# A change to a kernel

A Trainium2 kernel in raw Bass. Each change is traced through the code before it is run; then its result is given, and at the end why.

## The inputs

From the reference program:

~~~python
kernel_name = 'mk_macaron_d1_jaxref_r4_0ed17a'
~~~

The reference program's inputs, by name, type and shape:

~~~text
L0_attn_x: float32 [4, 1024, 512]
L0_attn_W_in: float32 [2048, 512]
L0_attn_conv_w: float32 [1024, 4]
L0_attn_conv_b: float32 [1024]
L0_attn_Wx: float32 [160, 1024]
L0_attn_dt_ln_w: float32 [128]
L0_attn_b_ln_w: float32 [16]
L0_attn_c_ln_w: float32 [16]
L0_attn_Wdt: float32 [1024, 128]
L0_attn_dt_bias: float32 [1024]
L0_attn_A: float32 [1024, 16]
L0_attn_D: float32 [1024]
L0_attn_Wout: float32 [512, 1024]
L0_ffn_gate_w: float32 [1408, 512]
L0_ffn_up_w: float32 [1408, 512]
L0_ffn_down_w: float32 [512, 1408]
L0_ffn_gate_s: float32 [1408]
L0_ffn_up_s: float32 [1408]
L0_ffn_down_s: float32 [512]
~~~

## The kernel

This version passes the check below. Parts that the changes do not touch are left out, as marked.

~~~python
from contextlib import ExitStack
import numpy as np
import concourse.bass as bass
from concourse import mybir
P = 128
TC = 512
NCH = 8
H = 512
NI = 8
N = 16
J = 11
R = 128
HALO = 3
SLOTS = 3
DWELL = 12.0
ISSUE, LAND = 0.42, 2.5
LATE = {"pe": 0.3, "act": 0.08, "dve": 0.08, "pool": 0.1}
SLACK = 0.3
PEF = 1.0
LAG = 3
CUT = 2
OPENING = (("ffn1", 0), ("prep_in", 0), ("dt0", 0), ("dt1", 0), ("gates", 0), ("dt2", 0), ("dt3", 0))
ROUND = (("ffn1",0),("dt1",1),("post",LAG),("dt2",1),("prep_in",0),("dt3",1),("ffn2",LAG),("dt0",0))
NT = 2
RANK = {"z": {}, "l": dict(pe=0, act=0, dve=0, pool=0, slack=SLACK), "c": dict(act=1, dve=1, pool=1, slack=SLACK),
        "m": dict(pe=1, act=1, dve=1, pool=1, slack=SLACK), "d": dict(act=2, dve=2, pool=2, slack=SLACK),
        "t": dict(pe=0, dve=3, act=3), "s": dict(act=4, dve=4, pool=4)}
GU, DN, WIN, WO = 0, 2 * J, 3 * J, 3 * J + 16
NPIECE = 3 * J + 16 + 8
EPS = 1e-5
F32 = mybir.dt.float32
F32R = mybir.dt.float32r
ALU = mybir.AluOpType
ACT = mybir.ActivationFunctionType
C_GS, C_US, C_DS, C_CW, C_CB, C_DTB, C_D, C_A = 0, 11, 22, 26, 58, 66, 74, 82
C_TLN = 210
NCONST = 211
class Counter:
    def __init__(self, handle):
        self.handle = handle
        self.n = 0
        self.own = None
    def up(self, by):
        self.n += by
        return (self, self.n)
def span(eng, n, block):
    if eng == "pe":
        return PEF * (0.107 if block else max(n / 2400.0, 0.107))
    if eng == "act":
        return 0.22 + n / 1200.0
    if eng == "dve":
        return 0.14 + n / 960.0
    return 0.13 + n / 455.0
class Thread:
    def __init__(self, rank, streams, counter, name, engines):
        self.rank = rank
        self.streams = streams
        self.c = {e: counter(f"{name}_{e}") for e in engines}
        for e in engines:
            self.c[e].own = e
    def put(self, eng, key, waits, fn, sem, time, table=None):
        waits = [w for w in waits if w is not None]
        self.streams.setdefault((eng, key), (self.rank, []))[1].append((waits, fn, sem, time, table))
    def op(self, eng, fn, *waits, n=TC, table=None):
        done = self.c[eng].up(1)
        self.put(eng, id(self), waits, fn, (self.c[eng], 1), span(eng, n, False), table)
        return done
    def matmul(self, fn, *waits, n=TC, block=False, last=False):
        done = self.c["pe"].up(1) if last else None
        self.put("pe", id(self), waits, fn, (self.c["pe"], 1) if last else None, span("pe", n, block))
        return done
    def dma(self, counter, out, in_, *waits):
        done = counter.up(16)
        size = 4
        for d in out.shape:
            size *= d
        self.put("sp", id(counter), waits, lambda e: e.dma_start(out, in_), (counter, 16), size / 370e3)
        return done
def merge(streams, start, begun=None):
# ... lines 80 to 89 left out
    while left:
        best = None
        for eng, those in by_engine.items():
            free = clock.get(eng, 0.0)
            for rank, k in those:
# ... lines 95 to 106 left out
                else:
# ... lines 108 to 111 left out
                    if best is None or cost < best[0]:
                        best = (cost, at, eng, k)
        assert best is not None, "the streams wait for each other"
        _, at, eng, k = best
        waits, fn, sem, time, tab = streams[k][1][heads[k]]
        heads[k] += 1
        left -= 1
        order.setdefault(eng, []).append((waits, fn, sem, at))
        if eng == "sp":
            clock[eng] = at + ISSUE
            dma[0] = max(dma[0], at + ISSUE) + time
            end = max(dma[0], at) + LAND
        else:
            if eng == "act" and tab:
# ... lines 126 to 128 left out
                table[0] = tab
            end = at + time
            clock[eng] = end
            end += LATE[eng]
        if sem is not None:
            c, by = sem
            c_now = reach.get((c, "now"), start.get(c, 0)) + by
# ... lines 136 to 139 left out
def play(eng, items, passed):
    for waits, fn, sem, _ in items:
        for counter, value in waits:
            if passed.get(counter, 0) < value:
                passed[counter] = value
                eng.wait_ge(counter.handle, value)
        ins = fn(eng)
        if sem is not None:
            ins.then_inc(sem[0].handle, sem[1])
def macaron(nc, x_in, wp_in, wx_in, wdt_in, const_in, lnw_in, ds_in, ident_in, out):
    ctx = ExitStack()
    with ctx:
        def sb(name, shape, dt=F32):
            return ctx.enter_context(nc.sbuf_tensor(name, shape, dt))
        counters = []
        def counter(name):
            counters.append(Counter(ctx.enter_context(nc.semaphore(name))))
            return counters[-1]
        def dram(name, shape, dt=F32):
            return nc.dram_tensor(name, shape, dt).ap()
# ... lines 160 to 164 left out
        sg_d = dram("sg_d", [NCH, NI, P, TC])
        dl_d = dram("dl_d", [NCH, NI, P, TC])
        du_d = dram("du_d", [NCH, NI, P, TC])
        b_d = dram("b_d", [NCH, N, TC])
        y_d = dram("y_d", [NCH * TC, NI * P])
        wring = sb("wring", [P, SLOTS, 2, 512], F32R)
        wxs = sb("wxs", [P, 2, NI, R + 2 * N], F32R)
        wdts = sb("wdts", [P, 2, NI * P], F32R)
        xnb = sb("xnb", [P, 4, H])
        xT = sb("xT", [P, 2, 4, TC], F32R)
        act = sb("act", [P, 2, J, TC], F32R)
        th = sb("th", [P, 2, TC])
        aa = sb("aa", [P, 3, TC])
        hd = sb("hd", [P, 3, TC])
        tb = sb("tb", [P, 8, TC])
        tsT = sb("tsT", [P, 2, TC], F32R)
        ssb = sb("ssb", [P, 4, R + 2 * N])
        ssq = sb("ssq", [P, 4, 3])
        rr = sb("rr", [P, 4, 3])
        bn = sb("bn", [P, 4, 32])
        bT = sb("bT", [P, P])
        st = sb("st", [P, 4, 6])
        mv = sb("mv", [P, 4, 2])
        ve = sb("ve", [P, 4])
        rs = sb("rs", [P, 4])
        nb = sb("nb", [P, 4])
        mhalf = sb("mhalf", [P, 12])
        hsave = sb("hsave", [P, NI, 4])
        cst = sb("cst", [P, NCONST])
        csh = sb("csh", [P, 11 + 11 + 4 + 40])
        lnw = sb("lnw", [P, 2 * N])
        ident = sb("ident", [P, P])
        losum = sb("losum", [P, WIN])
        lored = sb("lored", [P, 4])
        flag = sb("flag", [1, 1])
        spx = sb("spx", [P, 2, TC])
        spe = sb("spe", [P, 2, TC])
        spw = sb("spw", [P, 2, TC])
        dls = sb("dls", [P, 4, TC])
        dus = sb("dus", [P, 4, TC])
        bring = sb("bring", [P, 2, TC])
# ... lines 206 to 208 left out
        carry = sb("carry", [P, N, NI])
        cT = sb("cT", [P, 4, 4, N])
        pm = [ctx.enter_context(nc.psum_tensor(f"pm{i}", [P, 512], F32)) for i in range(6 - NT)]
        pa = [ctx.enter_context(nc.psum_tensor(f"pa{i}", [P, 512], F32)) for i in range(2)]
        pt = [ctx.enter_context(nc.psum_tensor(f"pt{i}", [P, 512], F32)) for i in range(NT)]
        streams = {}
        ENG = ("act", "dve", "pool", "pe")
        Z = Thread(RANK["z"], streams, counter, "z", ENG)
        M = Thread(RANK["m"], streams, counter, "m", ENG)
        L = Thread(RANK["l"], streams, counter, "l", ENG)
        D = Thread(RANK["d"], streams, counter, "d", ENG)
        S = Thread(RANK["s"], streams, counter, "s", ENG)
        T = Thread(RANK["t"], streams, counter, "t", ENG)
        C = Thread(RANK["c"], streams, counter, "c", ENG)
        threads = (Z, M, L, D, S, T, C)
        def ld(name, n=1):
            return [counter(f"{name}{i}") for i in range(n)]
        l_const, l_w, l_wst = ld("l_const"), ld("l_w", SLOTS), ld("l_wst", 4)
        l_xn, l_x, st_x, st_xn = ld("l_xn")[0], ld("l_x")[0], ld("st_x")[0], ld("st_xn")[0]
        st_u, st_g, st_dl, l_u = ld("st_u", 2), ld("st_g", 2), ld("st_dl")[0], ld("l_u", 5)
        st_b, l_y, l_g = ld("st_b")[0], ld("l_y", 2), ld("l_g", 6)
        l_dl, l_du, l_b, st_y = ld("l_dl", 4), ld("l_du", 4), ld("l_b", 2), ld("st_y", 2)
        l_ud, st_du = ld("l_ud")[0], ld("st_du")[0]
        stores = []
        def col(i, n=1):
            return cst[:, i:i + n]
        H_GS, H_US, H_DS, H_CW, H_CB = 0, 11, 22, 26, 58
        hc = lambda i: csh[:, i:i + 1]
        c0 = l_const[0]
        for dst, src in ((cst[:, :], const_in), (ident[:, :], ident_in),
                         (lnw[:, :], lnw_in.broadcast_to([P, 2 * N])), (dsb[:, :], ds_in.broadcast_to([P, H]))):
            t_const = Z.dma(c0, dst, src)
        t_half = Z.op("pool", lambda e: e.memset(mhalf[:, :], -0.5))
        t_bn0 = Z.op("pool", lambda e: e.memset(bn[:, :, :], 0.0))
        t_h1 = Z.op("dve", lambda e: e.tensor_scalar(csh[:, 0:11], col(C_GS, 11), 0.5, None, ALU.mult), t_const)
        Z.op("dve", lambda e: e.tensor_tensor(csh[:, 11:22], csh[:, 0:11], col(C_US, 11), ALU.mult), t_h1)
        t_dsb = Z.op("dve", lambda e: e.tensor_scalar(dsb[:, :], dsb[:, :], 0.5, None, ALU.mult))
        t_csh = Z.op("dve", lambda e: e.tensor_scalar(csh[:, 22:66], col(C_DS, 44), 0.5, None, ALU.mult))
        def stats(tt, t_x):
            t = L.op("dve", lambda e: e.bn_stats(st[:, tt, :], tb[:, 4 + tt, :]), t_x)
            return L.op("dve", lambda e: e.bn_aggr(mv[:, tt, :], st[:, tt, :]), t, n=16)
        def normalise(free, ln_out, s, c, t_mv):
            t = L.op("dve", lambda e: e.tensor_scalar(ve[:, :], mv[:, :, 1], EPS, None, ALU.add), t_mv, n=16)
            t = L.op("pool", lambda e: e.tensor_tensor(rs[:, :], ve[:, :], mhalf[:, 0:4], ALU.pow), t, t_half, n=900)
            t = L.op("dve", lambda e: e.scalar_tensor_tensor(
                nb[:, :], mv[:, :, 0], -1.0, rs[:, :], ALU.mult, ALU.mult), t, n=4)
            for tt in range(4):
                t_xn = L.op("act", lambda e, tt=tt: e.activation(
                    tb[:, tt, :], tb[:, 4 + tt, :], ACT.Identity, bias=nb[:, tt:tt + 1],
                    scale=rs[:, tt:tt + 1]), t, *free.get("tb0", ()))
            dst = xn_d[s][c * TC:(c + 1) * TC, :].rearrange("(t p) h -> p t h", p=P)
            ln_out[s, c] = L.dma(st_xn, dst, tb[:, 0:4, :], t_xn)
# ... lines 261 to 263 left out
        def pre_norm(free, ln_out, c):
            t = M.dma(l_x, tb[:, 4:8, :], x_in[c * TC:(c + 1) * TC, :].rearrange("(t p) h -> p t h", p=P),
                      *free.get("tb4", ()))
            for tt in range(4):
                t_mv = stats(tt, t)
            free["tb4"] = ()
            return normalise(free, ln_out, 0, c, t_mv)
        first_free, first_ln = {}, {}
        t_xn0 = pre_norm(first_free, first_ln, 0)
        l_wx, l_wd = ld("l_wx", 2), ld("l_wd")[0]
        def split_small():
            wxv = wxs[:, :, :, :].rearrange("p a k n -> p a (k n)")
# ... lines 276 to 293 left out
        def load_raw(n):
            r = raw_no[0] % 4
            raw_no[0] += 1
            return r, Z.dma(l_raw[r], sbuf[:, 0, r, :], wp_in[n], raw_free[r])
        def stage_checked(n, hi, r, t_raw, waits):
            t_hi = Z.op("act", lambda e: e.activation(hi, sbuf[:, 0, r, :], ACT.Copy), t_raw, *waits)
            raw_free[r] = check_tok[0] = Z.op("dve", lambda e: e.scalar_tensor_tensor(
                sbuf[:, 0, r, :], sbuf[:, 0, r, :], 1.0, hi.bitcast(F32),
                ALU.mult, ALU.not_equal, accum_out=losum[:, n:n + 1]), t_hi)
            t_s = piece_ready[n] = Z.dma(st_p[r], wsp[n, :, 0, :], hi.bitcast(F32), t_hi)
            return t_hi, (t_s, check_tok[0])
        def stage_whole(n, both, r, t_raw, waits):
            t_hi = Z.op("act", lambda e: e.activation(both[:, 0, :], sbuf[:, 0, r, :], ACT.Copy), t_raw, *waits)
            raw_free[r] = t_lo = Z.op("dve", lambda e: e.tensor_tensor(
                both[:, 1, :], sbuf[:, 0, r, :], both[:, 0, :], ALU.subtract), t_hi)
            t_s = piece_ready[n] = Z.dma(st_q[r], wsp[n], both.bitcast(F32), t_lo)
            return t_lo, (t_s,)
        def split_pieces(todo):
            raw = [load_raw(n) for n in todo[0:3]]
            for i, n in enumerate(todo):
                raw += [load_raw(n) for n in todo[i + 3:i + 4]]
                r, t_raw = raw[i]
                _, part_free[r] = stage_whole(n, parts[:, r, :, :].bitcast(F32R), r, t_raw, part_free[r])
        def work_out_flag():
            t = Z.op("dve", lambda e: e.tensor_reduce(lored[:, 0:1], losum[:, :], mybir.AxisListType.X, ALU.add),
                     check_tok[0], n=WIN)
            t = Z.op("dve", lambda e: e.tensor_scalar(lored[:, 1:2], lored[:, 0:1], 0.0, None, ALU.is_gt), t, n=1)
            t_one = Z.op("pool", lambda e: e.memset(lored[:, 2:3], 1.0), n=1)
            t = Z.matmul(lambda e: e.matmul(pt[0][0:1, 0:1], lored[:, 1:2], lored[:, 2:3], start=True, stop=True),
                         t, t_one, n=1, last=True)
            return Z.op("dve", lambda e: e.tensor_copy(flag[:, :], pt[0][0:1, 0:1]), t, n=1)
        begun = {}
        t_small = [None]
        def build(light, first=False):
# ... lines 328 to 359 left out
            def piece(n):
                k = ring_pos[1]
                assert plan[k][0] == n, (k, plan[k], n)
                while ring_pos[0] < min(k + SLOTS, len(plan)):
                    if ring_pos[0] >= SLOTS and ring_pos[0] - SLOTS >= k:
                        break
                    ring_load()
                ring_pos[1] += 1
                return (slot0 + k) % SLOTS, ring_tok[k]
            def release(slot, tok):
                t_slot_free[slot] += (tok,)
            bank_n = [begun.get("bank_n", 0)]
            bank_free = list(begun.get("bank_free", [()] * (6 - NT)))
            def bank():
                b = bank_n[0] % (6 - NT)
                bank_n[0] += 1
                return b, bank_free[b]
            PARTS = ((0, 0), (0, 1), (1, 0))
            HALF = ((0, 0), (0, 1))
            def mm(b, lhs, rhs, nk, n, waits, pairs=PARTS):
                total = len(pairs) * nk
                i = 0
                for pw, px in pairs:
                    for k in range(nk):
                        i += 1
                        f = lambda e, pw=pw, px=px, k=k, first=(i == 1), end=(i == total): e.matmul(
                            pm[b][:, 0:n], lhs(pw, k), rhs(px, k), start=first, stop=end)
                        t = M.matmul(f, *(waits if i == 1 else ()), n=n, last=(i == total))
                return t
            def turn(b, blocks, waits):
                for i, (dst, src) in enumerate(blocks):
                    f = lambda e, dst=dst, src=src: e.matmul(dst, src, ident[:, :], is_transpose=True,
                                                             start=True, stop=True)
                    w = tuple(waits) if i == 0 else ()
                    t = M.matmul(f, *w, block=True, last=(i == len(blocks) - 1))
                return t
            free = {}
            def freed(name):
                return free.get(name, ())
            def split(b_or_src, hi, lo, t_src, hi_eng="act", lo_eng="dve", waits=()):
                t_hi = M.op(hi_eng, lambda e: e.activation(hi, b_or_src, ACT.Copy), t_src, *waits)
                t_lo = M.op(lo_eng, lambda e: e.tensor_tensor(lo, b_or_src, hi, ALU.subtract), t_hi)
                return t_hi, t_lo
            def load_xn(s, c, ready):
                src = xn_d[s][c * TC:(c + 1) * TC, :].rearrange("(t p) h -> p t h", p=P)
                return M.dma(l_xn, xnb[:, :, :], src, *freed("xnb"), *ready)
            def make_xT(t_in, src=xnb):
                toks = []
                for k in range(4):
                    b, w = bank()
                    t = turn(b, [(pm[b][:, t * P:(t + 1) * P], src[:, t, k * P:(k + 1) * P])
                                 for t in range(4)], (t_in, *w))
                    t_hi, t_lo = split(pm[b][:, :], xT[:, 0, k, :], xT[:, 1, k, :], t, waits=freed("xT"))
                    bank_free[b] = (t_hi, t_lo)
                    toks += [t_hi, t_lo]
# ... lines 415 to 422 left out
            free.update(begun.get("free", first_free))
            def tail(nk, first_piece, scale, t_act, x_src, x_dst, s, c, last_out=False):
                if first:
                    t_x = None
                else:
                    t_x = M.dma(l_x, tb[:, 4:8, :], x_src[c * TC:(c + 1) * TC, :].rearrange("(t p) h -> p t h", p=P),
                                *freed("tb4"), *x_ready.get((id(x_src), c), ()))
                one = light and nk == J
                pairs = HALF if one else PARTS
                banks = [bank() for tt in range(4)]
                for k in range(nk):
                    half = k % 2 if one else 0
                    if half == 0:
                        slot, t_w = piece(first_piece + k)
                    for tt in range(4):
                        b, w = banks[tt]
                        for pw, px in pairs:
                            i, end = (pw, px) == (0, 0), (pw, px) == pairs[-1]
                            f = lambda e, b=b, pw=pw + half, px=px, k=k, tt=tt, slot=slot, start=(i and k == 0), stop=(end and k == nk - 1): e.matmul(
                                pm[b][:, :], act[:, px, k, tt * P:(tt + 1) * P], wring[:, slot, pw, :],
                                start=start, stop=stop)
                            ws = ((t_w, *t_act[k]) if i and tt == 0 else ()) + (tuple(w) if i and k == 0 else ())
                            last = end and (tt == 3 or k == nk - 1)
                            t = M.matmul(f, *ws, last=last)
                            if last and k == nk - 1:
                                banks[tt] = (b, t)
                    if half == 1 or not one or k == nk - 1:
                        release(slot, t)
                free["act"] = (t,)
                for tt in range(4):
                    b, t = banks[tt]
                    if scale is None:
                        t_o = M.op("dve", lambda e, b=b, tt=tt: e.tensor_tensor(
                            tb[:, tt, :], pm[b][:, :], dsb[:, :], ALU.mult), t, *freed("tb0"))
                        t_r = M.op("pool", lambda e, tt=tt: e.tensor_tensor(
                            tb[:, 4 + tt, :], tb[:, tt, :], tb[:, 4 + tt, :], ALU.add), t_o, t_x)
                    else:
                        t_r = t_o = M.op("dve", lambda e, b=b, tt=tt: e.scalar_tensor_tensor(
                            tb[:, 4 + tt, :], pm[b][:, :], scale, tb[:, 4 + tt, :], ALU.mult, ALU.add), t, t_x)
                    bank_free[b] = (t_o,)
                    if not last_out:
                        t_mv = stats(tt, t_r)
                if scale is None:
                    free["tb0"] = (t_r,)
                t_s = M.dma(st_x, x_dst[c * TC:(c + 1) * TC, :].rearrange("(t p) h -> p t h", p=P),
                            tb[:, 4:8, :], t_r)
                x_ready[id(x_dst), c] = (t_s,)
                free["tb4"] = (t_s,)
                if last_out:
                    stores.append(t_s)
                else:
                    t_xn = normalise(free, ln_out, s, c, t_mv)
                    if s == 1 and c == 0:
                        first_xn.append(t_xn)
            def ffn(one, c):
                s_in, s_out = (0, 1) if one else (2, None)
                if first:
                    t_xT = make_xT(t_xn0, tb)
                else:
                    t_xT = make_xT(xn_tok.pop((s_in, c)))
                    prefetch()
                a_tok = []
                for j in range(J):
                    r, q = j % 3, j % 2
                    slot, t_w = piece(GU + 2 * j)
                    b, w = bank()
                    t = gemm(b, slot, t_w, w, t_xT, 0 if light else None)
                    t_th = M.op("act", lambda e, b=b, q=q, j=j: e.activation(
                        th[:, q, :], pm[b][:, :], ACT.Tanh, scale=hc(H_GS + j)), t, *freed(("th", q)), table="tanh")
                    t_a = M.op("dve", lambda e, b=b, r=r, q=q: e.scalar_tensor_tensor(
                        aa[:, r, :], th[:, q, :], 1.0, pm[b][:, :], ALU.add, ALU.mult), t_th, *freed(("aa", r)))
                    free["th", q] = (t_a,)
                    bank_free[b] = (t_a,)
                    if not light:
                        slot, t_w = piece(GU + 2 * j + 1)
                    b, w = bank()
                    t = gemm(b, slot, t_w, w, t_xT, 1 if light else None)
                    t_h = M.op("dve", lambda e, b=b, r=r, j=j: e.scalar_tensor_tensor(
                        hd[:, r, :], aa[:, r, :], hc(H_US + j), pm[b][:, :], ALU.mult, ALU.mult),
                        t, t_a, *freed(("hd", r)))
                    bank_free[b] = (t_h,)
                    free["aa", r] = (t_h,)
                    t_hi, t_lo = split(hd[:, r, :], act[:, 0, j, :], act[:, 1, j, :], t_h, lo_eng="pool", waits=freed("act"))
                    free["hd", r] = (t_hi, t_lo)
                    a_tok.append((t_hi, t_lo))
                free["xT"] = (t,)
                if one:
                    tail(J, DN, None, a_tok, x_in, x2_d, 1, c)
                else:
                    tail(J, DN, None, a_tok, x3_d, out, None, c, last_out=True)
            def gemm(b, slot, t_w, w, t_xT, half=None):
                t = mm(b, lambda p, k: wring[:, slot, p if half is None else half, k * P:(k + 1) * P],
                       lambda p, k: xT[:, p, k, :], 4, TC, (t_w, *w, *t_xT), PARTS if half is None else HALF)
                if half != 0:
                    release(slot, t)
                return t
            scan_ready = {}
            post_ready = {}
            halves = {}
            def prep_in(c):
                even = c % 2 == 0
                src, t_in = (tb, first_xn[-1]) if c == 0 else (xnb, xn_tok.pop((1, c)))
                t_xT = make_xT(t_in, src)
                if c + 1 < NCH:
                    pre_norm(free, ln_out, c + 1)
                prefetch(0 if c == 0 else 1)
                u_tok, g_tok = [], []
                for i in range(NI):
                    r = i % 2
                    if c == 0 and light and i == NI - SLOTS + 1:
                        split_pieces(later)
                    slot, t_w = piece(WIN + i)
                    b, w = bank()
                    t = gemm(b, slot, t_w, w, t_xT)
                    cw = lambda k, i=i: hc(H_CW + 4 * i + k)
                    t_c = C.op("act", lambda e, b=b, r=r, i=i, cw=cw: e.activation(
                        aa[:, r, :], pm[b][:, :], ACT.Identity, bias=hc(H_CB + i), scale=cw(3)),
                        t, *freed(("aa", r)))
                    if even:
                        hs_tok[i] = C.op("dve", lambda e, b=b, i=i: e.tensor_copy(
                            hsave[:, i, 0:HALO], pm[b][:, TC - HALO:TC]), t_c, n=1)
                    for k in range(1, 4):
                        t_c = C.op("dve", lambda e, b=b, r=r, k=k, cw=cw: e.scalar_tensor_tensor(
                            aa[:, r, k:TC], pm[b][:, 0:TC - k], cw(3 - k), aa[:, r, k:TC], ALU.mult, ALU.add),
                            t_c)
                        if not even:
                            t_c = C.op("dve", lambda e, i=i, r=r, k=k, cw=cw: e.scalar_tensor_tensor(
                                aa[:, r, 0:k], hsave[:, i, HALO - k:HALO], cw(3 - k), aa[:, r, 0:k],
                                ALU.mult, ALU.add), t_c, hs_tok[i], n=1)
                    t_th = C.op("act", lambda e, b=b, r=r: e.activation(pm[b][:, :], aa[:, r, :], ACT.Tanh),
                                t_c, table="tanh")
                    t_u = C.op("dve", lambda e, b=b, r=r: e.scalar_tensor_tensor(
                        hd[:, r, :], pm[b][:, :], 1.0, aa[:, r, :], ALU.add, ALU.mult), t_th, *freed(("hd", r)))
                    free["aa", r] = (t_u,)
                    bank_free[b] = (t_u,)
                    t_hi = C.op("act", lambda e, r=r, i=i: e.activation(act[:, 0, i, :], hd[:, r, :], ACT.Copy),
                                t_u, *freed("act"))
                    t_lo = C.op("pool", lambda e, r=r, i=i: e.tensor_tensor(
                        act[:, 1, i, :], hd[:, r, :], act[:, 0, i, :], ALU.subtract), t_hi)
                    t_st = C.dma(st_u[r], u_d[c, i], hd[:, r, :], t_u)
                    u_tok.append(t_st)
                    free["hd", r] = (t_hi, t_lo, t_st)
                    if c and i < NI - 2:
                        g_tok.append(gate(c, i, t_xT))
# ... lines 567 to 572 left out
            def gates(c):
                for i in range(NI):
                    post_ready[c][1].append(gate(c, i, xT_tok[c]))
            xT_tok = {}
            def gate(c, i, t_xT):
                slot, t_w = piece(WIN + NI + i)
                b, w = bank()
                t = gemm(b, slot, t_w, w, t_xT)
                t_th = M.op("act", lambda e, b=b: e.activation(th[:, 1, :], pm[b][:, :], ACT.Tanh, scale=0.5),
                            t, *freed(("th", 1)), table="tanh")
                t_g = M.op("dve", lambda e, b=b: e.scalar_tensor_tensor(
                    hd[:, 2, :], th[:, 1, :], 1.0, pm[b][:, :], ALU.add, ALU.mult), t_th, *freed(("hd", 2)))
                free["th", 1] = (t_g,)
                bank_free[b] = (t_g,)
                t_st = M.dma(st_g[1], sg_d[c, i], hd[:, 2, :], t_g)
                free["hd", 2] = (t_st,)
                free["xT"] = (t,)
                return t_st
            def x_proj(c, t_hi, t_lo, late):
                for tt in range(4):
                    b, w = bank()
                    t = mm(b, lambda p, k, tt=tt: act[:, p, k, tt * P:(tt + 1) * P],
                           lambda p, k: wxs[:, p, k, :], NI, R + 2 * N, (*w, t_hi, t_lo, t_small[0]))
                    t_s = M.op("act", lambda e, b=b, tt=tt: e.activation(
                        ssb[:, tt, :], pm[b][:, 0:R + 2 * N], ACT.Copy), t, *freed("ssb"), n=160)
                    t_q = None
                    for a, (lo, hi_) in enumerate(((0, R), (R, R + N), (R + N, R + 2 * N))):
# ... lines 600 to 614 left out
                for tt in range(4):
# ... lines 616 to 620 left out
                    t_ct = L.op("dve", lambda e, tt=tt: e.scalar_tensor_tensor(
                        cT[:, c % 4, tt, :], ssb[:, tt, R + N:R + 2 * N], rr[:, tt, 2:3], lnw[:, N:2 * N],
                        ALU.mult, ALU.mult), *cT_free.get(c % 4, ()), n=N)
                free["rr"] = (t_ct,)
                halves[c] = (t_ct, post_ready[c][0])
                scan_ready[c] = [None] * NI, [None], t_ct
            tsT_tok = {}
            def dt0(c):
                t_ct, u_tok = halves[c]
                b, w = bank()
                t = turn(b, [(pm[b][:, tt * P:(tt + 1) * P], ssb[:, tt, 0:R]) for tt in range(4)],
                         (t_ct, *w))
                free["ssb"] = (t,)
                tsT_tok[c] = split(pm[b][:, :], tsT[:, 0, :], tsT[:, 1, :], t, waits=freed("tsT"))
                bank_free[b] = tsT_tok[c]
                b, w = bank()
                t = turn(b, [(pm[b][:, 0:P], bn[:, :, :].rearrange("p a b -> p (a b)"))], w)
                free["bn"] = (t,)
                t_bt = M.op("act", lambda e, b=b: e.activation(bT[:, :], pm[b][:, 0:P], ACT.Copy),
                            t, *freed("bT"), n=P)
                bank_free[b] = (t_bt,)
                for tt in range(4):
                    t_bs = M.dma(st_b, b_d[c, :, tt * P:(tt + 1) * P], bT[32 * tt:32 * tt + N, :], t_bt)
                free["bT"] = (t_bs,)
                scan_ready[c][1][0] = t_bs
                softplus(c, 0)
            def softplus(c, part):
                u_tok = halves[c][1]
                i0 = 2 * part
                for k in range(2):
# ... lines 651 to 654 left out
                    t_x = M.op("act", lambda e, b=b, k=k, i=i: e.activation(
                        spx[:, k, :], pm[b][:, :], ACT.Identity, bias=col(C_DTB + i)), t, *freed("spX"))
                    bank_free[b] = (t_x,)
                if part == 3:
                    free["tsT"] = (t,)
                n = 2 * TC
                t_e = D.op("act", lambda e: e.activation(spe[:, :, :], spx[:, :, :], ACT.Abs), t_x, *freed("spE"), n=n)
                t_e = D.op("act", lambda e: e.activation(spe[:, :, :], spe[:, :, :], ACT.Exp, scale=-1.0), t_e,
                           n=n, table="tanh")
                t_w = D.op("act", lambda e: e.activation(spw[:, :, :], spe[:, :, :], ACT.Identity, bias=1.0), t_e,
                           *freed("spW"), n=n)
                t_q = D.op("dve", lambda e: e.scalar_tensor_tensor(
                    spw[:, :, :], spw[:, :, :], 1.0, spe[:, :, :], ALU.subtract, ALU.subtract), t_w, n=n)
                t_l = D.op("act", lambda e: e.activation(spe[:, :, :], spe[:, :, :], ACT.Ln, bias=1.0), t_q,
                           n=n, table="ln")
                t_l = D.op("dve", lambda e: e.tensor_tensor(spe[:, :, :], spe[:, :, :], spw[:, :, :], ALU.subtract),
                           t_l, n=n)
                t_u = D.dma(l_ud, spw[:, :, :], u_d[c, i0:i0 + 2].rearrange("k p n -> p k n"),
                            u_tok[i0], u_tok[i0 + 1], t_l)
                t_d = D.op("dve", lambda e: e.scalar_tensor_tensor(
                    spx[:, :, :], spx[:, :, :], 0.0, spe[:, :, :], ALU.max, ALU.add), t_l, n=n)
                free["spE"] = (t_d,)
                t_du = D.op("pool", lambda e: e.tensor_tensor(spw[:, :, :], spx[:, :, :], spw[:, :, :], ALU.mult),
                            t_d, t_u, n=n)
                t_s1 = D.dma(st_dl, dl_d[c, i0:i0 + 2].rearrange("k p n -> p k n"), spx[:, :, :], t_d)
                t_s2 = D.dma(st_du, du_d[c, i0:i0 + 2].rearrange("k p n -> p k n"), spw[:, :, :], t_du)
                free["spX"] = (t_s1, t_du)
                free["spW"] = (t_s2,)
                for k in range(2):
                    scan_ready[c][0][i0 + k] = (t_s1, t_s2)
            def post(c):
                u_tok, g_tok = post_ready[c]
                y_tok = y_ready[c]
                a_tok = []
                ysb = xT[:, :, :, :].bitcast(F32)
                u_slot = [th[:, q, :] for q in range(2)] + [act[:, 0, k, :].bitcast(F32) for k in range(NI, J)]
                g_slot = [aa[:, q, :] for q in range(3)] + [act[:, 1, k, :].bitcast(F32) for k in range(NI, J)]
                u_free = [freed(("th", q)) for q in range(2)] + [freed("act")] * (J - NI)
                g_free = [freed(("aa", q)) for q in range(3)] + [freed("act")] * (J - NI)
                t_y = [M.dma(l_y[g], ysb[:, g, :, :], y_d[c * TC:(c + 1) * TC, g * 512:(g + 1) * 512].rearrange(
                    "(t p) n -> p t n", p=P), y_tok[g], *freed("xT")) for g in range(2)]
                for i in range(NI):
                    r, q, v = i % 3, i % 5, i % 6
                    t_u = M.dma(l_u[q], u_slot[q], u_d[c, i], u_tok[i], *u_free[q])
                    t_g = M.dma(l_g[v], g_slot[v], sg_d[c, i], g_tok[i], *g_free[v])
                    b, w = bank()
                    t = turn(b, [(pm[b][:, tt * P:(tt + 1) * P],
                                  ysb[:, i // 4, tt, (i % 4) * P:(i % 4 + 1) * P]) for tt in range(4)],
                             (t_y[i // 4], *w))
                    t_m = M.op("dve", lambda e, b=b, q=q, i=i: e.scalar_tensor_tensor(
                        pm[b][:, :], u_slot[q], col(C_D + i), pm[b][:, :], ALU.mult, ALU.add),
                        t, t_u)
                    u_free[q] = (t_m,)
                    t_h = M.op("dve", lambda e, b=b, r=r, v=v: e.tensor_tensor(
                        hd[:, r, :], pm[b][:, :], g_slot[v], ALU.mult), t_m, t_g, *freed(("hd", r)))
                    bank_free[b] = (t_h,)
                    g_free[v] = (t_h,)
                    t_hi, t_lo = split(hd[:, r, :], act[:, 0, i, :], act[:, 1, i, :], t_h, lo_eng="pool", waits=freed("act"))
                    free["hd", r] = (t_hi, t_lo)
                    a_tok.append((t_hi, t_lo))
                free["xT"] = (t,)
                for q in range(2):
                    free["th", q] = u_free[q]
                for q in range(3):
                    free["aa", q] = g_free[q]
                tail(NI, WO, 0.5, a_tok, x2_d, x3_d, 2, c)
            y_ready = {}
            sfree = {}
            bload = {}
            def sf(name):
                return sfree.get(name, ())
            cT_free = {}
            turn_no = [0]
            pt_no = [0]
            def scan(c):
                d_tok, (t_b,), t_ct = scan_ready[c]
                second = c % 2 == 1
                g0 = turn_no[0]
                dl_tok, du_tok, b_tok = {}, {}, {}
                def load_d(ig, k):
                    dl_tok[ig, k] = S.dma(l_dl[k], dls[:, k, :], dl_d[c, 4 * ig + k], d_tok[4 * ig + k][0],
                                          *sf(("dl", k)))
                def load_u(ig, k):
                    du_tok[ig, k] = S.dma(l_du[k], dus[:, k, :], du_d[c, 4 * ig + k], d_tok[4 * ig + k][1],
                                          *sf("du"))
                def load_b(g):
                    s2 = (g0 + g) % 2
                    b_tok[g] = S.dma(l_b[s2], bring[:, s2, :], b_d[c, g % N:g % N + 1, :].broadcast_to([P, TC]),
                                     t_b, *sf(("b", s2)))
                for k in range(4):
                    load_d(0, k)
                    load_u(0, k)
                load_b(0)
                for g in range(2 * N):
# ... lines 749 to 754 left out
                    for h in range(CUT):
                        t_p = S.op("pool", lambda e, s2=s2, s3=s3, h=h: e.tensor_tensor(
                            sbuf[:, s3, h * m:(h + 1) * m, :], dus[:, h * m:(h + 1) * m, :],
                            bring[:, s2:s2 + 1, :].broadcast_to([P, m, TC]), ALU.mult),
                            b_tok[g], *[du_tok[ig, k] for k in range(h * m, (h + 1) * m)], *sf(("sb", s3)), n=m * TC)
                        t_ps += [t_p] * m
                    sfree["b", s2] = (t_p,)
                    if n == N - 1:
                        sfree["du"] = (t_p,)
                        if ig == 0:
                            for k in range(4):
                                load_u(1, k)
                    for k in range(4):
                        i = 4 * ig + k
                        pb = k % 2
                        t_e = S.op("act", lambda e, k=k, i=i, pb=pb, n=n: e.activation(
                            pa[pb][:, :], dls[:, k, :], ACT.Exp, scale=col(C_A + i * N + n)),
                            dl_tok[ig, k], *sf(("pa", pb)), table="tanh")
                        if n == N - 1:
                            sfree["dl", k] = (t_e,)
                            if ig == 0:
                                load_d(1, k)
                        init = carry[:, n, i:i + 1] if second else 0.0
                        d = sbuf[:, s3, k, :]
                        t_sc = S.op("dve", lambda e, d=d, pb=pb, init=init: e.tensor_tensor_scan(
                            d, pa[pb][:, :], d, init, ALU.mult, ALU.add), t_e, t_ps[k],
                            *(sf("carry") if second else ()), n=2 * TC)
                        sfree["pa", pb] = (t_sc,)
                    t_c = None
                    if second:
                        sfree["carry_rd"] = (t_sc,)
                    else:
                        t_c = S.op("act", lambda e, s3=s3, ig=ig, n=n: e.activation(
                            carry[:, n, 4 * ig:4 * ig + 4], sbuf[:, s3, :, TC - 1], ACT.Copy),
                            t_sc, *sf("carry_rd"), n=4)
                        sfree["carry"] = (t_c,)
                    for tt in range(4):
                        pb = pt_no[0] % NT
                        pt_no[0] += 1
                        for k in range(4):
                            f = lambda e, tt=tt, k=k, s3=s3, pb=pb: e.matmul(
                                pt[pb][:, k * P:(k + 1) * P], sbuf[:, s3, k, tt * P:(tt + 1) * P], ident[:, :],
                                is_transpose=True, start=True, stop=True)
                            w = (t_sc, *sf(("pt", pb))) if k == 0 else ()
                            t_t = T.matmul(f, *w, block=True, last=(k == 3))
                        a = acc[:, tt, :]
                        if n == 0:
                            f = lambda e, tt=tt, a=a, c=c, pb=pb: e.activation(a, pt[pb][:, :], ACT.Copy,
                                                                               scale=cT[:, c % 4, tt, 0:1])
                            w = sf("acc")
                        else:
                            f = lambda e, tt=tt, a=a, c=c, pb=pb, n=n: e.scalar_tensor_tensor(
                                a, pt[pb][:, :], cT[:, c % 4, tt, n:n + 1], a, ALU.mult, ALU.add)
                            w = sf(("accw", ig, tt))
                        t_a = T.op("act" if n == 0 else "dve", f, t_t, t_ct, *w)
                        sfree["accw", ig, tt] = (t_a,)
                        sfree["pt", pb] = (t_a,)
                    sfree["sb", s3] = (t_t, t_c)
                    if n == N - 1:
                        t_s = T.dma(st_y[ig], y_d[c * TC:(c + 1) * TC, ig * 512:(ig + 1) * 512].rearrange(
                            "(t p) n -> p t n", p=P), acc[:, :, :], t_a)
                        sfree["acc"] = (t_s,)
                        y_ready.setdefault(c, []).append(t_s)
                cT_free[c % 4] = (t_a,)
                turn_no[0] += 2 * N
            hs_tok = [None] * NI
            xn_tok = {}
            if first:
                plan.extend((GU + 2 * j, "first") for j in range(J))
# ... lines 824 to 834 left out
            for c in range(NCH + LAG):
                m = [(k, c - lag) for k, lag in ROUND]
                order += [(kind, k) for kind, k in m if 0 <= k < NCH]
            order = [x for x in order if x not in OPENING]
            order[0:0] = OPENING[1 if light else 0:]
            for kind, c in order:
# ... lines 841 to 855 left out
                elif kind == "post":
                    plan.extend((n, "both") for n in range(WO, WO + 8))
            at = [0]
            KIND = dict(ffn1=0, prep_in=1, ffn2=2)
            want = [(KIND[k], c) for k, c in order if k in KIND and (k, c) != ("prep_in", 0)]
            def prefetch(step=1):
                at[0] += step
                if at[0] < len(want) and want[at[0]] in ln_out:
                    xn_tok[want[at[0]]] = load_xn(*want[at[0]], (ln_out[want[at[0]]],))
            def need_xn(key):
                if key not in xn_tok:
                    xn_tok[key] = load_xn(*key, (ln_out[key],))
# ... lines 868 to 925 left out
        def _(e):
            run(e, "sp")
        @block.scalar
        def _(e):
            run(e, "act")
        @block.vector
        def _(e):
            run(e, "dve")
        @block.gpsimd
        def _(e):
            run(e, "pool")
        @block.tensor
        def _(e):
            run(e, "pe")
def _cols(v, n):
    return np.ascontiguousarray(np.asarray(v).reshape(n, P).T)
def _pieces(w, rows, kk):
    return np.asarray(w).reshape(rows, P, kk, P).transpose(0, 3, 2, 1).reshape(rows, P, kk * P)
def kernel(**inputs):
# ... lines 945 to 966 left out
    args = [nc.dram_tensor(k, v.shape, mybir.dt.from_np(v.dtype), kind="ExternalInput").ap()
            for k, v in arrays.items()]
    out = nc.dram_tensor("out", [NCH * TC, H], F32, kind="ExternalOutput").ap()
# ... lines 970 to 973 left out
~~~

## The check

Each version is built for the chip and then run in the instruction-level simulator with its race detector on. The run must end, and the outputs must be finite and agree with the reference within bounds. A version can fail by a data race, a semaphore race, a deadlock, NaN or inf, wrong values, a read of memory that it has not written, or a refusal by the build. The simulator fills memory that was never written with NaN and refuses most reads of bytes that still belong to an earlier tile. The race detector takes semaphore waits and drains, with what follows from them, as order. Queue order serves between TensorE's matmuls and transposes, except in the row-tile case below; on another engine it does not order a compute instruction's write after an earlier compute instruction's read, whatever the distance. It also counts as data races, when nothing orders them, two engines on one PSUM bank and 32-partition quadrant, reads included; two matmuls from different row tiles of one tiling mode into one bank and quadrant; and two Pool instructions in which different Q7 cores both read or both write the same 16 partitions, the cores being counted from each operand's start partition. A wait on an engine's compute instruction covers its earlier compute instructions. Most reads of SBUF or PSUM bytes last written under another tensor's name are refused, padding included.

## Change 1, to the kernel above

~~~diff
--- before.py
+++ after.py
@@ -15,6 +15,7 @@
 DWELL = 12.0
 ISSUE, LAND = 0.42, 2.5
 LATE = {"pe": 0.3, "act": 0.08, "dve": 0.08, "pool": 0.1}
+SHARED = (8,)
 SLACK = 0.3
 PEF = 1.0
 LAG = 3
@@ -24,7 +25,7 @@
 NT = 2
 RANK = {"z": {}, "l": dict(pe=0, act=0, dve=0, pool=0, slack=SLACK), "c": dict(act=1, dve=1, pool=1, slack=SLACK),
         "m": dict(pe=1, act=1, dve=1, pool=1, slack=SLACK), "d": dict(act=2, dve=2, pool=2, slack=SLACK),
-        "t": dict(pe=0, dve=3, act=3), "s": dict(act=4, dve=4, pool=4)}
+        "t": dict(pe=0, dve=3, act=3, pool=3), "s": dict(act=4, dve=4, pool=4)}
 GU, DN, WIN, WO = 0, 2 * J, 3 * J, 3 * J + 16
 NPIECE = 3 * J + 16 + 8
 EPS = 1e-5
@@ -174,7 +175,8 @@
         xT = sb("xT", [P, 2, 4, TC], F32R)
         act = sb("act", [P, 2, J, TC], F32R)
         th = sb("th", [P, 2, TC])
-        aa = sb("aa", [P, 3, TC])
+        aa = sb("aa", [P, 2, TC])
+        tmp = sb("tmp", [P, 1, TC])
         hd = sb("hd", [P, 3, TC])
         tb = sb("tb", [P, 8, TC])
         tsT = sb("tsT", [P, 2, TC], F32R)
@@ -190,6 +192,7 @@
         nb = sb("nb", [P, 4])
         mhalf = sb("mhalf", [P, 12])
         hsave = sb("hsave", [P, NI, 4])
+        hfix = sb("hfix", [P, NI, 8])
         cst = sb("cst", [P, NCONST])
         csh = sb("csh", [P, 11 + 11 + 4 + 40])
         lnw = sb("lnw", [P, 2 * N])
@@ -226,7 +229,7 @@
         l_const, l_w, l_wst = ld("l_const"), ld("l_w", SLOTS), ld("l_wst", 4)
         l_xn, l_x, st_x, st_xn = ld("l_xn")[0], ld("l_x")[0], ld("st_x")[0], ld("st_xn")[0]
         st_u, st_g, st_dl, l_u = ld("st_u", 2), ld("st_g", 2), ld("st_dl")[0], ld("l_u", 5)
-        st_b, l_y, l_g = ld("st_b")[0], ld("l_y", 2), ld("l_g", 6)
+        st_b, l_y, l_g = ld("st_b")[0], ld("l_y", 2), ld("l_g", 5)
         l_dl, l_du, l_b, st_y = ld("l_dl", 4), ld("l_du", 4), ld("l_b", 2), ld("st_y", 2)
         l_ud, st_du = ld("l_ud")[0], ld("st_du")[0]
         stores = []
@@ -489,19 +492,19 @@
                     t = gemm(b, slot, t_w, w, t_xT, 0 if light else None)
                     t_th = M.op("act", lambda e, b=b, q=q, j=j: e.activation(
                         th[:, q, :], pm[b][:, :], ACT.Tanh, scale=hc(H_GS + j)), t, *freed(("th", q)), table="tanh")
-                    t_a = M.op("dve", lambda e, b=b, r=r, q=q: e.scalar_tensor_tensor(
-                        aa[:, r, :], th[:, q, :], 1.0, pm[b][:, :], ALU.add, ALU.mult), t_th, *freed(("aa", r)))
+                    t_a = M.op("dve", lambda e, b=b, q=q: e.scalar_tensor_tensor(
+                        aa[:, q, :], th[:, q, :], 1.0, pm[b][:, :], ALU.add, ALU.mult), t_th, *freed(("aa", q)))
                     free["th", q] = (t_a,)
                     bank_free[b] = (t_a,)
                     if not light:
                         slot, t_w = piece(GU + 2 * j + 1)
                     b, w = bank()
                     t = gemm(b, slot, t_w, w, t_xT, 1 if light else None)
-                    t_h = M.op("dve", lambda e, b=b, r=r, j=j: e.scalar_tensor_tensor(
-                        hd[:, r, :], aa[:, r, :], hc(H_US + j), pm[b][:, :], ALU.mult, ALU.mult),
+                    t_h = M.op("dve", lambda e, b=b, r=r, q=q, j=j: e.scalar_tensor_tensor(
+                        hd[:, r, :], aa[:, q, :], hc(H_US + j), pm[b][:, :], ALU.mult, ALU.mult),
                         t, t_a, *freed(("hd", r)))
                     bank_free[b] = (t_h,)
-                    free["aa", r] = (t_h,)
+                    free["aa", q] = (t_h,)
                     t_hi, t_lo = split(hd[:, r, :], act[:, 0, j, :], act[:, 1, j, :], t_h, lo_eng="pool", waits=freed("act"))
                     free["hd", r] = (t_hi, t_lo)
                     a_tok.append((t_hi, t_lo))
@@ -527,6 +530,18 @@
                     pre_norm(free, ln_out, c + 1)
                 prefetch(0 if c == 0 else 1)
                 u_tok, g_tok = [], []
+                if not even:
+                    cw4 = csh[:, H_CW:H_CW + 4 * NI].rearrange("p (i k) -> p i k", k=4)
+                    at = {3: 0, 2: 4, 1: 6}
+                    for k in (3, 2, 1):
+                        C.op("pool", lambda e, k=k: e.tensor_tensor(
+                            hfix[:, :, at[k]:at[k] + k], hsave[:, :, HALO - k:HALO],
+                            cw4[:, :, 3 - k:4 - k].broadcast_to([P, NI, k]), ALU.mult),
+                            *(hs_tok if k == 3 else ()), *freed("hfix"), n=8)
+                    for k in (2, 1):
+                        t_fix = C.op("pool", lambda e, k=k: e.tensor_tensor(
+                            hfix[:, :, 0:k], hfix[:, :, 0:k], hfix[:, :, at[k]:at[k] + k], ALU.add), n=8)
+                    free["hsave"] = (t_fix,)
                 for i in range(NI):
                     r = i % 2
                     if c == 0 and light and i == NI - SLOTS + 1:
@@ -540,15 +555,14 @@
                         t, *freed(("aa", r)))
                     if even:
                         hs_tok[i] = C.op("dve", lambda e, b=b, i=i: e.tensor_copy(
-                            hsave[:, i, 0:HALO], pm[b][:, TC - HALO:TC]), t_c, n=1)
+                            hsave[:, i, 0:HALO], pm[b][:, TC - HALO:TC]), t_c, *freed("hsave"), n=1)
+                    else:
+                        free["hfix"] = (C.op("dve", lambda e, i=i, r=r: e.tensor_tensor(
+                            aa[:, r, 0:HALO], aa[:, r, 0:HALO], hfix[:, i, 0:HALO], ALU.add), t_c, t_fix, n=1),)
                     for k in range(1, 4):
                         t_c = C.op("dve", lambda e, b=b, r=r, k=k, cw=cw: e.scalar_tensor_tensor(
                             aa[:, r, k:TC], pm[b][:, 0:TC - k], cw(3 - k), aa[:, r, k:TC], ALU.mult, ALU.add),
                             t_c)
-                        if not even:
-                            t_c = C.op("dve", lambda e, i=i, r=r, k=k, cw=cw: e.scalar_tensor_tensor(
-                                aa[:, r, 0:k], hsave[:, i, HALO - k:HALO], cw(3 - k), aa[:, r, 0:k],
-                                ALU.mult, ALU.add), t_c, hs_tok[i], n=1)
                     t_th = C.op("act", lambda e, b=b, r=r: e.activation(pm[b][:, :], aa[:, r, :], ACT.Tanh),
                                 t_c, table="tanh")
                     t_u = C.op("dve", lambda e, b=b, r=r: e.scalar_tensor_tensor(
@@ -667,7 +681,7 @@
                     spw[:, :, :], spw[:, :, :], 1.0, spe[:, :, :], ALU.subtract, ALU.subtract), t_w, n=n)
                 t_l = D.op("act", lambda e: e.activation(spe[:, :, :], spe[:, :, :], ACT.Ln, bias=1.0), t_q,
                            n=n, table="ln")
-                t_l = D.op("dve", lambda e: e.tensor_tensor(spe[:, :, :], spe[:, :, :], spw[:, :, :], ALU.subtract),
+                t_l = D.op("pool", lambda e: e.tensor_tensor(spe[:, :, :], spe[:, :, :], spw[:, :, :], ALU.subtract),
                            t_l, n=n)
                 t_u = D.dma(l_ud, spw[:, :, :], u_d[c, i0:i0 + 2].rearrange("k p n -> p k n"),
                             u_tok[i0], u_tok[i0 + 1], t_l)
@@ -688,13 +702,13 @@
                 a_tok = []
                 ysb = xT[:, :, :, :].bitcast(F32)
                 u_slot = [th[:, q, :] for q in range(2)] + [act[:, 0, k, :].bitcast(F32) for k in range(NI, J)]
-                g_slot = [aa[:, q, :] for q in range(3)] + [act[:, 1, k, :].bitcast(F32) for k in range(NI, J)]
+                g_slot = [aa[:, q, :] for q in range(2)] + [act[:, 1, k, :].bitcast(F32) for k in range(NI, J)]
                 u_free = [freed(("th", q)) for q in range(2)] + [freed("act")] * (J - NI)
-                g_free = [freed(("aa", q)) for q in range(3)] + [freed("act")] * (J - NI)
+                g_free = [freed(("aa", q)) for q in range(2)] + [freed("act")] * (J - NI)
                 t_y = [M.dma(l_y[g], ysb[:, g, :, :], y_d[c * TC:(c + 1) * TC, g * 512:(g + 1) * 512].rearrange(
                     "(t p) n -> p t n", p=P), y_tok[g], *freed("xT")) for g in range(2)]
                 for i in range(NI):
-                    r, q, v = i % 3, i % 5, i % 6
+                    r, q, v = i % 3, i % 5, i % 5
                     t_u = M.dma(l_u[q], u_slot[q], u_d[c, i], u_tok[i], *u_free[q])
                     t_g = M.dma(l_g[v], g_slot[v], sg_d[c, i], g_tok[i], *g_free[v])
                     b, w = bank()
@@ -715,7 +729,7 @@
                 free["xT"] = (t,)
                 for q in range(2):
                     free["th", q] = u_free[q]
-                for q in range(3):
+                for q in range(2):
                     free["aa", q] = g_free[q]
                 tail(NI, WO, 0.5, a_tok, x2_d, x3_d, 2, c)
             y_ready = {}
@@ -806,9 +820,17 @@
                             f = lambda e, tt=tt, a=a, c=c, pb=pb, n=n: e.scalar_tensor_tensor(
                                 a, pt[pb][:, :], cT[:, c % 4, tt, n:n + 1], a, ALU.mult, ALU.add)
                             w = sf(("accw", ig, tt))
-                        t_a = T.op("act" if n == 0 else "dve", f, t_t, t_ct, *w)
+                        if n in SHARED:
+                            t_s = T.op("act", lambda e, tt=tt, c=c, pb=pb, n=n: e.activation(
+                                tmp[:, 0, :], pt[pb][:, :], ACT.Copy, scale=cT[:, c % 4, tt, n:n + 1]),
+                                t_t, t_ct, *sf("tmp"))
+                            t_a = T.op("pool", lambda e, a=a: e.tensor_tensor(a, a, tmp[:, 0, :], ALU.add), t_s, *w)
+                            sfree["tmp"] = (t_a,)
+                            sfree["pt", pb] = (t_s,)
+                        else:
+                            t_s = t_a = T.op("act" if n == 0 else "dve", f, t_t, t_ct, *w)
+                            sfree["pt", pb] = (t_a,)
                         sfree["accw", ig, tt] = (t_a,)
-                        sfree["pt", pb] = (t_a,)
                     sfree["sb", s3] = (t_t, t_c)
                     if n == N - 1:
                         t_s = T.dma(st_y[ig], y_d[c * TC:(c + 1) * TC, ig * 512:(ig + 1) * 512].rearrange(
~~~

### Trace

1. The hunks, in order.
 - `SHARED = (8,)` is a new constant, and RANK "t" gains `pool=3`.
 - `aa` shrinks from 3 to 2 slots of 2048 B. `tmp` [P,1,TC] adds 2048 B, and `hfix` [P,8,8] adds 256 B.
 - `l_g` goes from 6 to 5 counters.
 - `ffn` indexes `aa` by `q = j % 2` instead of `r`.
 - `prep_in`, odd chunks: five Pool ops on `hfix`, one DVE add into `aa[:, r, 0:HALO]` per block, and the small DVE corrections inside the k loop are removed. In even chunks the `hsave` copy waits on `freed("hsave")`.
 - `softplus`: the subtraction into `spe` moves from DVE to Pool.
 - `post`: `g_slot` has 5 entries and `v = i % 5`.
 - `scan`: for n = 8 an ACT copy from `pt[pb]` into `tmp`, then a Pool add into `acc`.

2. Space. 2048 B go and 2048 + 256 B come, so growth is 256 B per partition. The total cannot be formed, because some allocations are left out (`sbuf`, `acc`, `dsb`).

3. `ffn` with two `aa` slots. At j = 0, 1, 2, q is 0, 1, 0. The `t_a` write at j = 2 waits on `freed(("aa", 0))`, which is `t_h` of j = 0, the DVE read of that slot. At j = 10, q = 0 waits on j = 8. `t_h` reads `aa[:, q, :]` and waits `t_a`; the lambda binds `q=q`. Slots agree.

4. `post`. Is any slot loaded before its reader ends? `v` runs 0..4, 0, 1, 2. At i = 5, `l_g[0]` loads `aa[0]` with `g_free[0] = (t_h,)` of i = 0. At i = 7, v = 2 is `act[:, 1, 8, :]`, guarded by `t_h` of i = 2. Five counters cover indices 0..4. Afterwards `free["aa", q] = g_free[q]` for q = 0, 1 holds i = 5 and i = 6. The act-backed slots are released by tail's last matmul token, whose matmuls wait on `t_act[7]`, later than every `t_h`. Closed.

5. `softplus`. The Pool subtraction waits `t_l`, the ACT Ln, which itself waited `t_q` on DVE, so both `spe` and `spw` are written. The load into `spw` waits the Pool token before overwriting, and the DVE max/add waits it as well. All operands are in SBUF, which is legal for Pool.

6. `scan`, n = 8. ACT reads PSUM `pt[pb]` after `t_t` and writes `tmp` after `sf("tmp")`, which is the previous Pool read. The first trip has no earlier reader. Pool reads `tmp` after `t_s` and `acc` after `sf(("accw", ig, tt))`, the DVE token of n = 7. At n = 9 the DVE waits the new Pool `accw`. `sfree["pt", pb] = (t_s,)` keeps the next transpose behind the ACT read. `t_s` is reused as a name, but the y store assigns it afresh before use. `cT_free` holds the last DVE token, which follows the Pool add and so the ACT read of `cT`. Pool touches no PSUM here. This part is ordered.

7. `hfix` arithmetic, in an odd chunk. Products: k = 3 puts `hsave[0:3]*cw0` at 0:3; k = 2 puts `hsave[1:3]*cw1` at 4:6; k = 1 puts `hsave[2:3]*cw2` at 6:7. The sums fold 4:6 into 0:2 and 6:7 into 0:1. That equals the three removed corrections. The local dict `at` does not disturb `prefetch`, which closes over the list in `build`.

8. Cross-engine order of `hfix` and `hsave`. The first Pool product waits all of `hs_tok`, DVE copies from the even chunk; the later Pool ops queue behind that wait. `csh` columns 26.. come from `t_csh`, an earlier DVE instruction, and a wait on an engine's compute instruction covers its earlier compute instructions. The next even copy waits `t_fix`. The next odd chunk's products wait `freed("hfix")`, the last DVE reader. These cross-engine links hold.

9. Order among the five Pool ops. The fold is `C.op("pool", ... hfix[:, :, 0:k], hfix[:, :, 0:k], hfix[:, :, at[k]:at[k] + k], ALU.add), n=8)` with no wait at all. The k = 2 fold reads and writes 0:2; the k = 1 fold then writes 0:1. Does anything order that write after the earlier read? Each op increments `c_pool`, but no fold waits on it. Every operand starts at partition 0, so each Q7 core stays on its own partitions, and the Trainium skill (GPSIMD) says a core starts N+1 after finishing its share of N. On silicon the fold may therefore come out right. The check, however, does not let queue order off TensorE order a write after an earlier read, so this pair is exposed.

10. DVE neighbours of the new halo add, in chunk 1, i = 0. ACT writes `aa[:, 0, :]` and its token is `t_c`. Then DVE issues
 `aa[:, r, 0:HALO], aa[:, r, 0:HALO], hfix[:, i, 0:HALO], ALU.add), t_c, t_fix, n=1),)`
 and its token goes only to `free["hfix"]`; `t_c` is not reassigned. Next comes the k = 1 step, which reads and writes `aa[:, r, 1:TC]` and waits only `t_c`, still the ACT token. Both touch elements 1 and 2 of the same slot: the add reads and writes them, and then k = 1 reads and writes them.

11. Could another wait stand in for it? The removed corrections assigned `t_c`, so each following step waited on the one before. Now k = 1's wait on `c_act` was already satisfied before the halo add, and `play` does not even re-emit a passed value. k = 2 waits k = 1's `c_dve` value, which comes too late for this pair. Other threads' instructions may be interleaved by `merge` (partly left out), but no printed dependency puts the add's completion before k = 1. The Trainium skill (VectorE) says the per-op DRAIN does not make a same-engine read-after-write safe, and reports stale data read by a next op with no semaphore.

12. Repetition. The pattern recurs for i = 0..7 in chunks 1, 3, 5, 7, in whichever build emits `prep_in` for them. Element 0 is not touched by the k loop and is read by Tanh after the last `t_c`, so the exposed bytes are elements 1 and 2.

13. Weighing. The `aa` resize, `softplus`, `post` and the shared accumulation close. Two places in the convolution halo lack a wait: the Pool folds, and DVE `aa[0:3]` followed by `aa[1:TC]`. The second is the firmer, since neither a token nor a queue rule covers it. A cyclic wait or an illegal operand was not found. Wrong values would need stale reads to materialise, and the race detector would object to the unordered pair itself. The forecast is a data race in the first odd `prep_in`, with some doubt left for left-out code in `merge` and `run` that might add waits.

Verdict before the run: it fails with a data race (chance of passing: 21 in 100).

### Result

The version failed with a data race.

~~~text
RaceCondition: Single-core race (core 0)
READ(hfix) without proper synchronization with prior op WRITE(hfix) which is Pool instruction #35, but this READ is only synchronized with Pool instructions through #32.
Prior Instruction I-34645 :  PL TensorTensor wait:S[c_dve]>=36 out=[dt.float32@hfix_set:[[64, 128], [8, 8], [1, 3]]] in=[dt.float32@hsave_set:[[32, 128], [4, 8], [1, 3]], dt.float32@csh_set+26:[[66, 128], [4, 8], [0, 3]]] op=AluOpType.mult  update:S[c_pool]++1
Current Instruction I-34648 :  PL TensorTensor out=[dt.float32@hfix_set:[[64, 128], [8, 8], [1, 2]]] in=[dt.float32@hfix_set:[[64, 128], [8, 8], [1, 2]], dt.float32@hfix_set+4:[[64, 128], [8, 8], [1, 2]]] op=AluOpType.add  update:S[c_pool]++1
~~~

## Trying a fix

Step 9 found it: Pool instruction #35, I-34645, is the k = 3 product. The k = 2 fold, I-34648, has no wait and is covered only through #32. Each fold needs the preceding `c_pool` token. Step 10's DVE pair has the same slip and needs `t_c` reassigned.

~~~diff
--- before.py
+++ after.py
@@ -535,5 +535,5 @@
                     at = {3: 0, 2: 4, 1: 6}
                     for k in (3, 2, 1):
-                        C.op("pool", lambda e, k=k: e.tensor_tensor(
+                        t_fix = C.op("pool", lambda e, k=k: e.tensor_tensor(
                             hfix[:, :, at[k]:at[k] + k], hsave[:, :, HALO - k:HALO],
                             cw4[:, :, 3 - k:4 - k].broadcast_to([P, NI, k]), ALU.mult),
@@ -541,5 +541,5 @@
                     for k in (2, 1):
                         t_fix = C.op("pool", lambda e, k=k: e.tensor_tensor(
-                            hfix[:, :, 0:k], hfix[:, :, 0:k], hfix[:, :, at[k]:at[k] + k], ALU.add), n=8)
+                            hfix[:, :, 0:k], hfix[:, :, 0:k], hfix[:, :, at[k]:at[k] + k], ALU.add), t_fix, n=8)
                     free["hsave"] = (t_fix,)
                 for i in range(NI):
@@ -558,6 +558,7 @@
                             hsave[:, i, 0:HALO], pm[b][:, TC - HALO:TC]), t_c, *freed("hsave"), n=1)
                     else:
-                        free["hfix"] = (C.op("dve", lambda e, i=i, r=r: e.tensor_tensor(
-                            aa[:, r, 0:HALO], aa[:, r, 0:HALO], hfix[:, i, 0:HALO], ALU.add), t_c, t_fix, n=1),)
+                        t_c = C.op("dve", lambda e, i=i, r=r: e.tensor_tensor(
+                            aa[:, r, 0:HALO], aa[:, r, 0:HALO], hfix[:, i, 0:HALO], ALU.add), t_c, t_fix, n=1)
+                        free["hfix"] = (t_c,)
                     for k in range(1, 4):
                         t_c = C.op("dve", lambda e, b=b, r=r, k=k, cw=cw: e.scalar_tensor_tensor(
~~~

The k = 2 fold now waits for all three products, and the k = 1 fold waits for the k = 2 fold. The k = 1 convolution step waits for the halo add on `aa`. The new waits name only earlier instructions, so no cycle arises, and no space or increment is added. The remaining doubt lies in a later fault in `scan` or `post` that this stop hid, or in a left-out line. Chance of passing: 87 in 100.

The patched version passed the check.

The run confirms that the patched version passes the check; it was not run on a chip. The patch cures the fault with real waits and keeps the whole change. It gives up overlap between each fold and the Pool operation before it, and between the halo add and the k = 1 step. The first fold also waits for the k = 1 product, which it does not read. The DVE hunk was not tested alone, so its need is not proven.

## Why change 1 failed

The rule comes from the check: among compute instructions, waits and drains, with what follows from them, give order, while queue order serves only between TensorE's matmuls and transposes, except in the row-tile case. It holds for a read after a write on Pool too. Before the change, each small correction on DVE waited on `t_c` and reassigned it, so every neighbour was ordered.

Whether a chip would read stale `hfix` here is unclear. The operands start at partition 0, so each core reads its own partitions. The Trainium skill's measured stale read on the GPSIMD engine concerns a different core, and it says completion does not hold back the next instruction.

The trace in hindsight. Step 9 decided it, by finding folds "with no wait at all". It asked the wrong question, though: "order that write after the earlier read". The reported pair is a read after an unordered product write.

Step 13 is false in "The second is the firmer": the Pool pair was the one reported, and it lacks a token and a queue rule just as much. Step 9's "may therefore come out right" is a guess.

The DVE pair of steps 10 and 11 is not named by the message; by the check's rule it is likely a second race. The patched version removes it by `t_c = C.op("dve", ...)`. By the stale same-engine reads that step 11 cites, that pair could also harm a chip.

To carry over. When a change adds a chain of small Pool or DVE operations on one buffer, check that each one is ordered, by its own wait or one that its engine passed before it, by what these waits cover, or by a drain, after the operation whose output it reads or overwrites and after the earlier reads of the bytes it writes, including between neighbours on the same engine.
